# A change to a kernel

A Trainium2 kernel in Tile for eight cores. Each change is traced through the code before it is run; then its result is given, and at the end why.

## The reference

~~~python
import numpy as np
import jax
import jax.numpy as jnp
def _softmax(x, axis=-1):
    return jax.nn.softmax(x, axis=axis)
def _gelu(x):
    return jax.nn.gelu(x, approximate=True)
def _silu(x):
    return jax.nn.silu(x)
def _sigmoid(x):
    return jax.nn.sigmoid(x)
def _layernorm(x, axis=-1, eps=1e-05):
    m = jnp.mean(x, axis=axis, keepdims=True)
    v = jnp.var(x, axis=axis, keepdims=True)
    return (x - m) / jnp.sqrt(v + eps)
def _scatter_add(tgt, idx, src, axis=0):
    return tgt.at[idx].add(src)
def _segment_sum(src, seg, n):
    return jax.ops.segment_sum(src, seg, n)
kernel_name = 'mk_recurrent_d1_jaxref_r4_265dea'
def setup_float32(seed: int=0):
    np.random.seed(seed)
    _w = jnp.asarray
    def _L0_attn_setup():
        import jax, jax.numpy as jnp
        import numpy as np
        HEADS = 16
        def fenwick_mask(T):
            m = np.zeros((T, T), dtype=bool)
            for i in range(T):
                j = i + 1
                while j <= T:
                    m[i, j - 1] = True
                    j += j & -j
                step = 1
                while i - step >= 0:
                    m[i, i - step] = True
                    step *= 2
            m &= np.tril(np.ones((T, T), dtype=bool))
            return jnp.asarray(m)
        key = jax.random.key(0)
        ks = jax.random.split(key, 4)
        B, T, C = (2, 512, 256)
        x = jax.random.normal(ks[0], (B, T, C), dtype=jnp.float32)
        W_qkv = jax.random.normal(ks[1], (C, 3 * C), dtype=jnp.float32) * C ** (-0.5)
        b_qkv = jnp.zeros((3 * C,), dtype=jnp.float32)
        W_proj = jax.random.normal(ks[2], (C, C), dtype=jnp.float32) * C ** (-0.5)
        b_proj = jnp.zeros((C,), dtype=jnp.float32)
        return {'x': x, 'W_qkv': W_qkv, 'b_qkv': b_qkv, 'W_proj': W_proj, 'b_proj': b_proj}
    _L0_attn_in = _L0_attn_setup()
    def _L0_ffn_setup():
        import jax, jax.numpy as jnp
        import numpy as np
        DIM = 256
        HID = 256
        N_ROUTED = 7
        N_SHARED = 1
        TOP_K = 2
        B, S = (4, 512)
        key = jax.random.key(0)
        ks = jax.random.split(key, 8)
        sc = 0.02
        return {'x': jax.random.normal(ks[0], (B, S, DIM), jnp.float32), 'gate_w': jax.random.normal(ks[1], (N_ROUTED, DIM), jnp.float32) * sc, 'expert_bias': jnp.zeros((N_ROUTED,), jnp.float32), 'sw1': jax.random.normal(ks[2], (DIM, HID), jnp.float32) * sc, 'sb1': jnp.zeros((HID,), jnp.float32), 'sw2': jax.random.normal(ks[3], (HID, DIM), jnp.float32) * sc, 'sb2': jnp.zeros((DIM,), jnp.float32), 'rw1': jax.random.normal(ks[4], (N_ROUTED, DIM, HID), jnp.float32) * sc, 'rb1': jnp.zeros((N_ROUTED, HID), jnp.float32), 'rw2': jax.random.normal(ks[5], (N_ROUTED, HID, DIM), jnp.float32) * sc, 'rb2': jnp.zeros((N_ROUTED, DIM), jnp.float32)}
    _L0_ffn_in = _L0_ffn_setup()
    _d = {'L0_attn_x': _L0_attn_in['x'], 'L0_attn_W_qkv': _L0_attn_in['W_qkv'], 'L0_attn_b_qkv': _L0_attn_in['b_qkv'], 'L0_attn_W_proj': _L0_attn_in['W_proj'], 'L0_attn_b_proj': _L0_attn_in['b_proj'], 'L0_ffn_gate_w': _L0_ffn_in['gate_w'], 'L0_ffn_expert_bias': _L0_ffn_in['expert_bias'], 'L0_ffn_sw1': _L0_ffn_in['sw1'], 'L0_ffn_sb1': _L0_ffn_in['sb1'], 'L0_ffn_sw2': _L0_ffn_in['sw2'], 'L0_ffn_sb2': _L0_ffn_in['sb2'], 'L0_ffn_rw1': _L0_ffn_in['rw1'], 'L0_ffn_rb1': _L0_ffn_in['rb1'], 'L0_ffn_rw2': _L0_ffn_in['rw2'], 'L0_ffn_rb2': _L0_ffn_in['rb2']}
    _x0 = _d['L0_attn_x']
    _d['L0_attn_x'] = jax.random.normal(jax.random.fold_in(jax.random.key(0), 1), (8, 512, 256), dtype=_x0.dtype)
    del _x0
    return _d
def reference_float32(L0_attn_x, L0_attn_W_qkv, L0_attn_b_qkv, L0_attn_W_proj, L0_attn_b_proj, L0_ffn_gate_w, L0_ffn_expert_bias, L0_ffn_sw1, L0_ffn_sb1, L0_ffn_sw2, L0_ffn_sb2, L0_ffn_rw1, L0_ffn_rb1, L0_ffn_rw2, L0_ffn_rb2):
    def _L0_attn_ref(x, W_qkv, b_qkv, W_proj, b_proj):
        import jax, jax.numpy as jnp
        import numpy as np
        HEADS = 16
        def fenwick_mask(T):
            m = np.zeros((T, T), dtype=bool)
            for i in range(T):
                j = i + 1
                while j <= T:
                    m[i, j - 1] = True
                    j += j & -j
                step = 1
                while i - step >= 0:
                    m[i, i - step] = True
                    step *= 2
            m &= np.tril(np.ones((T, T), dtype=bool))
            return jnp.asarray(m)
        B, T, C = x.shape
        H = HEADS
        Dh = C // H
        scale = Dh ** (-0.5)
        qkv = (x @ W_qkv + b_qkv).reshape(B, T, 3, H, Dh)
        qkv = jnp.transpose(qkv, (2, 0, 3, 1, 4))
        q, k, v = (qkv[0], qkv[1], qkv[2])
        attn = jnp.einsum('bhtd,bhsd->bhts', q, k) * scale
        mask = fenwick_mask(T)
        attn = jnp.where(mask[None, None], attn, -jnp.inf)
        attn = jax.nn.softmax(attn, axis=-1)
        out = jnp.einsum('bhts,bhsd->bhtd', attn, v)
        out = jnp.transpose(out, (0, 2, 1, 3)).reshape(B, T, C)
        return out @ W_proj + b_proj
    def _L0_ffn_ref(x, gate_w, expert_bias, sw1, sb1, sw2, sb2, rw1, rb1, rw2, rb2):
        import jax, jax.numpy as jnp
        import numpy as np
        DIM = 256
        HID = 256
        N_ROUTED = 7
        N_SHARED = 1
        TOP_K = 2
        B, S = (4, 512)
        b, s, d = x.shape
        xf = x.reshape(-1, d)
        sh = jax.nn.gelu(xf @ sw1 + sb1, approximate=False) @ sw2 + sb2
        sh = sh / N_SHARED
        logits = xf @ gate_w.T + jax.lax.stop_gradient(expert_bias)
        topv, topi = jax.lax.top_k(logits, TOP_K)
        w = jax.nn.softmax(topv, axis=-1)
        combine = jnp.sum(jax.nn.one_hot(topi, N_ROUTED, dtype=xf.dtype) * w[..., None], axis=1)
        h = jax.nn.gelu(jnp.einsum('td,edh->eth', xf, rw1) + rb1[:, None, :], approximate=False)
        out_e = jnp.einsum('eth,ehd->etd', h, rw2) + rb2[:, None, :]
        routed = jnp.einsum('te,etd->td', combine, out_e)
        return (sh + routed).reshape(b, s, d)
    x = L0_attn_x
    xn = _layernorm(x, axis=-1)
    s = _L0_attn_ref(xn, L0_attn_W_qkv, L0_attn_b_qkv, L0_attn_W_proj, L0_attn_b_proj)
    g = _silu(_L0_ffn_ref(xn, L0_ffn_gate_w, L0_ffn_expert_bias, L0_ffn_sw1, L0_ffn_sb1, L0_ffn_sw2, L0_ffn_sb2, L0_ffn_rw1, L0_ffn_rb1, L0_ffn_rw2, L0_ffn_rb2))
    x = x + s * g
    return x
_drawn_inputs = setup_float32
def setup_float32(seed=0):
    import zlib
    import numpy as np
    out = dict(_drawn_inputs(seed))
    spreads = {'L0_attn_b_qkv': (0.0, 0.8),
     'L0_attn_b_proj': (0.0, 0.8),
     'L0_ffn_expert_bias': (0.0, 0.699),
     'L0_ffn_sb1': (0.0, 0.8),
     'L0_ffn_sb2': (0.0, 0.307),
     'L0_ffn_rb1': (0.0, 0.8),
     'L0_ffn_rb2': (0.0, 0.451)}
    factors = {'L0_ffn_gate_w': 3.374,
     'L0_ffn_sw1': 4.221,
     'L0_ffn_sw2': 3.936,
     'L0_ffn_rw1': 5.871,
     'L0_ffn_rw2': 5.484}
    for name, (base, spread) in spreads.items():
        noise = np.random.default_rng([zlib.crc32(name.encode()), seed]).standard_normal(out[name].shape)
        drawn = base * np.exp(spread * noise) if base else spread * noise
        out[name] = jnp.asarray(drawn.astype(out[name].dtype))
    for name, factor in factors.items():
        out[name] = (out[name] * factor).astype(out[name].dtype)
    return out
def setup_inputs():
    return {k: jnp.asarray(v).astype(jnp.bfloat16) for k, v in setup_float32(0).items()}
def reference(**inputs):
    out = reference_float32(**{k: v.astype(jnp.float32) for k, v in inputs.items()})
    return jax.tree.map(lambda v: v.astype(jnp.bfloat16), out)
~~~

## The kernel

This version passes the check below.

~~~python
import concourse.bass as bass
import concourse.tile as tile
from concourse import mybir
from concourse.libnrt import (
    PhysicalAddress,
    get_dma_mask_from_physical,
    logical_to_physical_core_id,
)
from concourse.masks import make_identity
F32 = mybir.dt.float32
BF16 = mybir.dt.bfloat16
AF = mybir.ActivationFunctionType
ALU = mybir.AluOpType
AX = mybir.AxisListType
PSUM = bass.MemoryType.PSUM
DRAM = bass.MemoryType.DRAM
DIAGS = [0, 1, 2, 4, 8, 16, 32, 64, 128, 256]
ND = 10
NEG = -1.0e30
POOL_PRODUCTS = [(0, 0), (0, 1), (1, 9), (1, 0), (1, 1)]
def input_shard_spec():
    return {"L0_attn_x": (("core_a", "core_b", "hbm"), None, None)}
def kernel(tc: tile.TileContext, ins: dict, outs: list) -> None:
    nc = tc.nc
    V, A, P, T, S = nc.vector, nc.scalar, nc.gpsimd, nc.tensor, nc.sync
    x_d = ins["L0_attn_x"]
    wqkv_d, bqkv_d = ins["L0_attn_W_qkv"], ins["L0_attn_b_qkv"]
    wp_d, bp_d = ins["L0_attn_W_proj"], ins["L0_attn_b_proj"]
    gate_d, eb_d = ins["L0_ffn_gate_w"], ins["L0_ffn_expert_bias"]
    sw1_d, sb1_d = ins["L0_ffn_sw1"], ins["L0_ffn_sb1"]
    sw2_d, sb2_d = ins["L0_ffn_sw2"], ins["L0_ffn_sb2"]
    rw1_d, rb1_d = ins["L0_ffn_rw1"], ins["L0_ffn_rb1"]
    rw2_d, rb2_d = ins["L0_ffn_rw2"], ins["L0_ffn_rb2"]
    out_d = outs[0]
    with (
        tc.tile_pool(name="const", bufs=1) as cp,
        tc.tile_pool(name="work", bufs=1) as wp,
        tc.tile_pool(name="rot", bufs=2) as rp,
        tc.tile_pool(name="dram", bufs=1, space=DRAM) as dp,
        tc.tile_pool(name="psg", bufs=3, space=PSUM) as pg,
        tc.tile_pool(name="psh", bufs=3, space=PSUM) as ph,
        tc.tile_pool(name="pso", bufs=2, space=PSUM) as po,
        tc.manual_schedule(
            engines={
                mybir.EngineType.Activation,
                mybir.EngineType.DVE,
                mybir.EngineType.Pool,
                mybir.EngineType.SP,
                mybir.EngineType.PE,
            }
        ),
    ):
        x = wp.tile([128, 4, 256], BF16, name="x")
        xv = x_d[0].rearrange("(b p) c -> p b c", p=128)
        grow = cp.tile([14, 128], BF16, name="grow")
        rows = cp.tile([20, 128], BF16, name="rows")
        wqkv = cp.tile([128, 2, 768], BF16, name="wqkv")
        wqkv_v = wqkv_d.rearrange("(k p) n -> p k n", p=128)
        w1 = cp.tile([128, 16, 256], BF16, name="w1")
        w2 = cp.tile([128, 16, 256], BF16, name="w2")
        wpr = cp.tile([128, 2, 256], BF16, name="wpr")
        bvb = cp.tile([128, 2], BF16, name="bvb")
        rw1v = rw1_d.rearrange("e (k p) h -> p (e k) h", p=128)
        rw2v = rw2_d.rearrange("e (k p) h -> p (e k) h", p=128)
        S.dma_start(out=x[:, 0:2], in_=xv[:, 0:2])
        S.dma_start(out=x[:, 2:4], in_=xv[:, 2:4])
        S.dma_start(out=grow[:], in_=gate_d.rearrange("e (k p) -> (e k) p", p=128))
        S.dma_start(out=wqkv[:, 0], in_=wqkv_v[:, 0])
        S.dma_start(out=wqkv[:, 1], in_=wqkv_v[:, 1])
        v_dr = dp.tile([528, 256], BF16, name="v_dr")
        warm = cp.tile([128, 512], BF16, name="warm")
        V.memset(warm[:], 0.0)
        S.dma_start(out=v_dr[0:16], in_=warm[0:16, 0:256])
        S.dma_start(out=rows[0:4], in_=bqkv_d[0:512].rearrange("(r p) -> r p", p=128))
        S.dma_start(out=w1[:, 14:16], in_=sw1_d.rearrange("(k p) h -> p k h", p=128))
        S.dma_start(out=w1[:, 0:6], in_=rw1v[:, 0:6])
        S.dma_start(out=w1[:, 6:14], in_=rw1v[:, 6:14])
        S.dma_start(out=w2[:, 14:16], in_=sw2_d.rearrange("(k p) h -> p k h", p=128))
        with nc.allow_non_contiguous_dma("256 bias elements"):
            for a in range(2):
                S.dma_start(
                    out=bvb[:, a : a + 1],
                    in_=bqkv_d[512:768].rearrange("(h a d o) -> a d h o", a=2, d=8, o=1)[a],
                )
        for a in range(2):
            S.dma_start(
                out=wpr[:, a], in_=wp_d.rearrange("(h a d) c -> a d h c", a=2, d=8)[a]
            )
        b2 = cp.tile([128, 4, 256], BF16, name="b2")
        V.memset(b2[:], 0.0)
        bp = cp.tile([128, 256], BF16, name="bp")
        S.dma_start(out=bp[:], in_=bp_d[:].partition_broadcast(128))
        S.dma_start(out=w2[:, 0:14], in_=rw2v[:, 0:14])
        for b in range(4):
            S.dma_start(out=b2[b:28:4, b], in_=rb2_d[:, :])
            S.dma_start(out=b2[28 + b : 29 + b, b], in_=sb2_d[:].rearrange("(o c) -> o c", o=1))
        ident = cp.tile([128, 128], BF16, name="ident")
        V.memset(ident[:], 0.0)
        P.affine_select(
            out=ident[:],
            in_=ident[:],
            pattern=[[-1, 128]],
            compare_op=ALU.not_equal,
            fill=1.0,
            base=0,
            channel_multiplier=1,
        )
        ident = ident[:]
        ebias = cp.tile([128, 7], BF16, name="ebias")
        P.dma_start(out=ebias[:], in_=eb_d[:].partition_broadcast(128))
        P.dma_start(out=rows[4:18], in_=rb1_d.rearrange("e (k p) -> (e k) p", p=128))
        P.dma_start(out=rows[18:20], in_=sb1_d[:].rearrange("(k p) -> k p", p=128))
        eps = cp.tile([128, 1], F32, name="eps")
        V.memset(eps[:], 1e-5)
        dummy = cp.tile([128, 1], F32, name="dummy")
        A.activation(out=dummy[:], in_=eps[:], func=AF.Sqrt)
        ones = cp.tile([128, 128], BF16, name="ones")
        V.memset(ones[:], 1.0)
        kT = wp.tile([128, 2, 768], BF16, name="kT")
        V.memset(kT[:, :, 0:256], 0.0)
        vs = wp.tile([128, 8, 4, 256], BF16, name="vs")
        V.memset(vs[0:64, 6:8, 0, :], 0.0)
        L = wp.tile([128, 4, 8], F32, name="L")
        comb = wp.tile([128, 8, 4], BF16, name="comb")
        V.memset(L[:], NEG)
        combT = wp.tile([128, 128], BF16, name="combT")
        V.memset(combT[:], 0.0)
        V.memset(comb[:], 1.0)
        warm_ps = ph.tile([128, 512], F32, name="warm_ps", tag="h")
        for _ in range(5):
            T.matmul(warm_ps[:], lhsT=warm[:, 0:128], rhs=warm[:], start=True, stop=True)
        hsel = cp.tile([128, 8], BF16, name="hsel")
        P.memset(hsel[:], 1.0)
        P.affine_select(
            out=hsel[:], in_=hsel[:], pattern=[[-16, 8]], compare_op=ALU.is_ge,
            fill=0.0, base=0, channel_multiplier=1,
        )
        P.affine_select(
            out=hsel[:], in_=hsel[:], pattern=[[16, 8]], compare_op=ALU.is_ge,
            fill=0.0, base=15, channel_multiplier=-1,
        )
        maskn = cp.tile([128, 2, ND, 16], BF16, name="maskn")
        P.memset(maskn[:], 0.0)
        for i, d in enumerate(DIAGS):
            if d == 0:
                continue
            if d >= 128:
                P.memset(maskn[:, 0 : (2 if d == 256 else 1), i], NEG)
            else:
                P.affine_select(
                    out=maskn[:, 0, i],
                    in_=maskn[:, 0, i],
                    pattern=[[0, 16]],
                    compare_op=ALU.is_ge,
                    fill=NEG,
                    base=-d,
                    channel_multiplier=1,
                )
        stats = wp.tile([128, 4, 6], F32, name="stats")
        mv = wp.tile([128, 4, 2], F32, name="mv")
        rstd = wp.tile([128, 4], F32, name="rstd")
        xn = wp.tile([128, 4, 256], BF16, name="xn")
        xT = wp.tile([128, 2, 512], BF16, name="xT")
        xnT = wp.tile([128, 2, 512], BF16, name="xnT")
        cols = cp.tile([128, 20], F32, name="cols")
        gT = cp.tile([128, 7, 2], BF16, name="gT")
        bv = cp.tile([128, 2], F32, name="bv")
        xT_ps = po.tile([128, 2, 512], BF16, name="xT_ps", tag="f")
        for b in range(4):
            for k in range(2):
                T.transpose(
                    xT_ps[:, k, b * 128 : (b + 1) * 128], x[:, b, k * 128 : (k + 1) * 128], ident
                )
        g_ps = po.tile([128, 14], BF16, name="g_ps", tag="f")
        T.transpose(g_ps[:], grow[:], ident[0:14, 0:14])
        T.matmul(warm_ps[:], lhsT=warm[:, 0:128], rhs=warm[:], start=True, stop=True)
        rsd = [slice(0, 2), slice(2, 4)]
        def root(g):
            A.activation(out=rstd[:, rsd[g]], in_=mv[:, rsd[g], 1], func=AF.Sqrt, bias=eps[:])
        def normalize(g):
            V.reciprocal(out=rstd[:, rsd[g]], in_=rstd[:, rsd[g]])
            for b in (2 * g, 2 * g + 1):
                V.tensor_scalar(
                    out=xn[:, b],
                    in0=x[:, b],
                    scalar1=mv[:, b, 0:1],
                    scalar2=rstd[:, b : b + 1],
                    op0=ALU.subtract,
                    op1=ALU.mult,
                )
        def transpose_xn(g):
            xnT_ps = pg.tile([128, 2, 256], BF16, name="xnT_ps", tag="g")
            for b in range(2):
                for k in range(2):
                    T.transpose(
                        xnT_ps[:, k, b * 128 : (b + 1) * 128],
                        xn[:, g * 2 + b, k * 128 : (k + 1) * 128],
                        ident,
                    )
            V.tensor_copy(out=xnT[:, :, g * 256 : (g + 1) * 256], in_=xnT_ps[:])
        V.bn_stats(out=stats[:, 0], in_=x[:, 0])
        V.bn_stats(out=stats[:, 1], in_=x[:, 1])
        V.bn_aggr(out=mv[:, 0], in_=stats[:, 0])
        V.bn_aggr(out=mv[:, 1], in_=stats[:, 1])
        root(0)
        V.bn_stats(out=stats[:, 2], in_=x[:, 2])
        normalize(0)
        V.bn_stats(out=stats[:, 3], in_=x[:, 3])
        V.bn_aggr(out=mv[:, 2], in_=stats[:, 2])
        V.bn_aggr(out=mv[:, 3], in_=stats[:, 3])
        A.copy(out=xT[:, 0], in_=xT_ps[:, 0])
        A.copy(out=gT[:].rearrange("p e k -> p (e k)"), in_=g_ps[:])
        A.copy(out=xT[:, 1], in_=xT_ps[:, 1])
        root(1)
        transpose_xn(0)
        normalize(1)
        lg_ps = po.tile([128, 5, 7], F32, name="lg_ps", tag="f")
        for b in range(4):
            for k in range(2):
                T.matmul(
                    lg_ps[:, b],
                    lhsT=xT[:, k, b * 128 : (b + 1) * 128],
                    rhs=gT[:, :, k],
                    start=k == 0,
                    stop=k == 1,
                )
        for k in range(2):
            T.matmul(lg_ps[:, 4], lhsT=ones[:], rhs=gT[:, :, k], start=k == 0, stop=k == 1)
        lg = wp.tile([128, 5, 7], F32, name="lg")
        r1 = wp.tile([128, 4, 7], F32, name="r1")
        r2 = wp.tile([128, 4, 7], F32, name="r2")
        m8 = wp.tile([128, 4, 8], F32, name="m8")
        th = wp.tile([128, 4], F32, name="th")
        wt = wp.tile([128, 4], F32, name="wt")
        bc47 = lambda ap: ap.unsqueeze(2).to_broadcast([128, 4, 7])
        A.copy(out=lg[:], in_=lg_ps[:])
        A.activation(out=dummy[:], in_=eps[:], func=AF.Gelu)
        P.tensor_tensor(
            out=r1[:],
            in0=lg[:, 4].unsqueeze(1).to_broadcast([128, 4, 7]),
            in1=bc47(mv[:, :, 0]),
            op=ALU.mult,
        )
        P.tensor_tensor(out=r1[:], in0=lg[:, 0:4], in1=r1[:], op=ALU.subtract)
        P.tensor_tensor(out=r1[:], in0=r1[:], in1=bc47(rstd[:]), op=ALU.mult)
        P.tensor_tensor(
            out=L[:, :, 0:7],
            in0=r1[:],
            in1=ebias[:].unsqueeze(1).to_broadcast([128, 4, 7]),
            op=ALU.add,
        )
        qT = wp.tile([128, 2, 512], BF16, name="qT")
        cols_ps = po.tile([128, 20], BF16, name="cols_ps", tag="f")
        T.transpose(cols_ps[:], rows[:], ident[0:20, 0:20])
        def project_v(h):
            ps = ph.tile([128, 2, 256], F32, name="v_ps", tag="h")
            for j in range(2):
                b = h * 2 + j
                for k in range(2):
                    T.matmul(
                        ps[:, j],
                        lhsT=xnT[:, k, b * 128 : (b + 1) * 128],
                        rhs=wqkv[:, k, 512:768],
                        start=k == 0,
                        stop=k == 1,
                    )
            return ps
        def keep_v(h, ps):
            A.copy(
                out=vs[:, 0, h * 2 : h * 2 + 2].rearrange("p j (d h) -> p j d h", h=16),
                in_=ps[:].rearrange("p j (h d) -> p j d h", d=16),
            )
        def project_qk(which, h):
            first = which == h == 0
            ps = (ph if first else pg).tile(
                [128, 2, 256], F32, name="qk_ps", tag="h" if first else "g"
            )
            for a in range(2):
                for k in range(2):
                    c0 = which * 256 + a * 128
                    T.matmul(
                        ps[:, a],
                        lhsT=wqkv[:, k, c0 : c0 + 128],
                        rhs=xnT[:, k, h * 256 : (h + 1) * 256],
                        start=k == 0,
                        stop=k == 1,
                    )
            for a in range(2):
                bcol = cols[:, which * 2 + a : 1 + which * 2 + a]
                if which == 0:
                    A.activation(
                        out=qT[:, a, h * 256 : (h + 1) * 256],
                        in_=ps[:, a],
                        func=AF.Identity,
                        bias=bcol,
                    )
                else:
                    V.tensor_scalar(
                        out=kT[:, a, (h + 1) * 256 : (h + 2) * 256],
                        in0=ps[:, a],
                        scalar1=bcol,
                        scalar2=None,
                        op0=ALU.add,
                    )
        v0 = project_v(0)
        V.tensor_copy(out=cols[:], in_=cols_ps[:])
        transpose_xn(1)
        for b in range(4):
            V.max(out=m8[:, b], in_=L[:, b])
        V.tensor_tensor(out=th[:], in0=m8[:, :, 0], in1=m8[:, :, 1], op=ALU.subtract)
        V.tensor_tensor(out=r1[:], in0=L[:, :, 0:7], in1=bc47(m8[:, :, 0]), op=ALU.is_ge)
        V.tensor_tensor(out=r2[:], in0=L[:, :, 0:7], in1=bc47(m8[:, :, 1]), op=ALU.is_ge)
        project_qk(0, 0)
        project_qk(1, 0)
        A.activation(out=th[:], in_=th[:], func=AF.Tanh, scale=0.5)
        P.tensor_scalar(
            out=wt[:], in0=th[:], scalar1=-0.5, scalar2=0.5, op0=ALU.mult, op1=ALU.add
        )
        P.tensor_tensor(out=r1[:], in0=r1[:], in1=bc47(th[:]), op=ALU.mult)
        P.tensor_tensor(out=r2[:], in0=r2[:], in1=bc47(wt[:]), op=ALU.mult)
        P.tensor_tensor(out=comb[:, 0:7].rearrange("p e b -> p b e"), in0=r1[:], in1=r2[:], op=ALU.add)
        P.tensor_copy(out=bv[:], in_=bvb[:])
        keep_v(0, v0)
        project_qk(0, 1)
        project_qk(1, 1)
        keep_v(1, project_v(1))
        def shift_v(i):
            d = DIAGS[i]
            if d <= 16:
                S.dma_start(
                    out=vs[:, i],
                    in_=v_dr[16 - d : 528 - d].rearrange("(b p) c -> p b c", p=128),
                )
            else:
                S.dma_start(out=vs[d:128, i], in_=vs[0 : 128 - d, 0])
                S.dma_start(out=vs[0:d, i, 1:4], in_=vs[128 - d : 128, 0, 0:3])
        sc = []
        for g in range(2):
            sc_g = pg.tile([128, 2, ND, 16], F32, name="sc", tag="g")
            sc.append(sc_g)
        T.matmul(
            sc[0][:].rearrange("p b d h -> p (b d h)"),
            lhsT=ident,
            rhs=maskn[:].rearrange("p b d h -> p (b d h)"),
            start=True,
            stop=False,
            skip_group_check=True,
        )
        prods = {}
        def product(g, i):
            d = DIAGS[i]
            lo = max(g * 256, d // 128 * 128)
            hi = (g + 1) * 256
            on_pool = (g, i) in POOL_PRODUCTS
            pr = rp.tile([128, 2, 256], BF16, name="pr", tag="prp" if on_pool else "pr", bufs=8)
            (P if on_pool else V).tensor_tensor(
                out=pr[:, :, 0 : hi - lo],
                in0=qT[:, :, lo:hi],
                in1=kT[:, :, 256 + lo - d : 256 + hi - d],
                op=ALU.mult,
            )
            prods[g, i] = pr, lo, hi
        def score(g, i):
            if (g, i) not in prods:
                product(g, i)
            pr, lo, hi = prods[g, i]
            for b in range(lo // 128, hi // 128):
                for a in range(2):
                    T.matmul(
                        sc[g][:, b - g * 2, i, a * 8 : (a + 1) * 8],
                        lhsT=pr[:, a, b * 128 - lo : (b + 1) * 128 - lo],
                        rhs=hsel[:],
                        start=g > 0,
                        stop=True,
                        skip_group_check=True,
                    )
        hT = wp.tile([128, 8, 2, 512], BF16, name="hT")
        bc = wp.tile([128, 7, 512], BF16, name="bc")
        def first_layer(e, j, act=True, keep=False):
            ps = (pg if keep else ph).tile(
                [128, 512], F32, name="h_ps", tag="g" if keep else "h"
            )
            for k in range(2):
                T.matmul(
                    ps[:],
                    lhsT=w1[:, 2 * e + k, j * 128 : (j + 1) * 128],
                    rhs=xnT[:, k],
                    start=k == 0,
                    stop=k == 1,
                )
            if act:
                activate(e, j, ps)
            return ps
        def activate(e, j, ps):
            bcol = 18 if e == 7 else 4 + 2 * e
            A.activation(
                out=hT[:, e, j], in_=ps[:], func=AF.Gelu, bias=cols[:, bcol + j : bcol + j + 1]
            )
        def gate(e, engine):
            engine.tensor_tensor(
                out=hT[:, e],
                in0=hT[:, e],
                in1=bc[:, e].unsqueeze(1).to_broadcast([128, 2, 512]),
                op=ALU.mult,
            )
        sxs = []
        def before_exp(g):
            mx = rp.tile([128, 2, 16], F32, name="mx", tag="mx")
            V.tensor_reduce(
                out=mx[:], in_=sc[g][:].rearrange("p b d h -> p b h d"), axis=AX.X, op=ALU.max
            )
            sx = rp.tile([128, 2, ND, 16], F32, name="sx", tag="sx")
            V.tensor_tensor(
                out=sx[:],
                in0=sc[g][:],
                in1=mx[:].unsqueeze(2).to_broadcast([128, 2, ND, 16]),
                op=ALU.subtract,
            )
            sxs.append(sx)
        for i in POOL_PRODUCTS:
            product(*i)
        cT_ps = po.tile([32, 128], BF16, name="cT_ps", tag="f")
        comb_dr = dp.tile([7, 512], BF16, name="comb_dr")
        S.dma_start(out=v_dr[16:528].rearrange("(b p) c -> p b c", p=128), in_=vs[:, 0])
        T.transpose(cT_ps[:], comb[:].rearrange("p e b -> p (e b)"), ident)
        A.copy(out=combT[0:32], in_=cT_ps[:])
        S.dma_start(out=comb_dr[:].rearrange("e (b t) -> (e b) t", b=4), in_=combT[0:28])
        shift_v(7)
        shift_v(6)
        def load_bc(lo, hi):
            S.dma_start(
                out=bc[:, lo:hi].rearrange("p e t -> p (e t)"),
                in_=comb_dr[lo:hi].rearrange("e t -> (e t)").partition_broadcast(128),
            )
        first_layer(7, 0)
        first_layer(7, 1)
        load_bc(0, 3)
        shift_v(1)
        shift_v(2)
        shift_v(3)
        shift_v(4)
        shift_v(5)
        load_bc(3, 5)
        load_bc(5, 7)
        first_layer(0, 0)
        for g in range(2):
            for i in (2, 3, 4, 5, 6, 7, 8):
                product(g, i)
        for i in (2, 3, 0, 1):
            score(0, i)
        first_layer(0, 1)
        for i in (4, 5, 6):
            score(0, i)
        first_layer(1, 0)
        score(0, 7)
        score(0, 8)
        before_exp(0)
        score(1, 9)
        first_layer(1, 1)
        for i in (2, 3, 4, 0):
            score(1, i)
        late0 = first_layer(2, 0, False)
        for i in (5, 6, 1, 7, 8):
            score(1, i)
        before_exp(1)
        late = first_layer(2, 1, False)
        gate(0, V)
        gate(1, P)
        wn = wp.tile([128, 4, ND, 16], BF16, name="wn")
        for g in range(2):
            A.activation(out=sxs[g][:], in_=sxs[g][:], func=AF.Exp, scale=0.25)
        activate(2, 0, late0)
        activate(2, 1, late)
        gate(2, P)
        def after_exp(g):
            sx = sxs[g]
            sm = rp.tile([128, 2, 16], F32, name="sm", tag="sm")
            V.tensor_reduce(
                out=sm[:], in_=sx[:].rearrange("p b d h -> p b h d"), axis=AX.X, op=ALU.add
            )
            V.reciprocal(out=sm[:], in_=sm[:])
            V.tensor_tensor(
                out=wn[:, g * 2 : g * 2 + 2],
                in0=sx[:],
                in1=sm[:].unsqueeze(2).to_broadcast([128, 2, ND, 16]),
                op=ALU.mult,
            )
        av_all = []
        avT = wp.tile([128, 2, 512], BF16, name="avT")
        tsls = [slice(b * 128, (b + 1) * 128) for b in range(4)]
        far = {}
        def far_values(b):
            fp = rp.tile([128, 2, 256], BF16, name="fp", tag="fp")
            for n, back in enumerate((1, 2)):
                P.tensor_tensor(
                    out=fp[:, n].rearrange("p (d h) -> p d h", h=16),
                    in0=vs[:, 0, b - back].rearrange("p (d h) -> p d h", h=16),
                    in1=wn[:, b, 8 + n].unsqueeze(1).to_broadcast([128, 16, 16]),
                    op=ALU.mult,
                )
            far[b] = [fp[:, 0], fp[:, 1]]
        def near_values(b, i0):
            i1 = i0 + 4
            if i0 == 0:
                prods[b] = rp.tile([128, ND, 256], BF16, name="prod", tag="prod", bufs=4)
            prod = prods[b]
            v4 = lambda ap: ap.rearrange("p i (d h) -> p i d h", h=16)
            V.tensor_tensor(
                out=v4(prod[:, i0:i1]),
                in0=v4(vs[:, i0:i1, b]),
                in1=wn[:, b, i0:i1].unsqueeze(2).to_broadcast([128, 4, 16, 16]),
                op=ALU.mult,
            )
        def end_values(b):
            prod = prods[b]
            V.tensor_tensor(out=prod[:, 0:4], in0=prod[:, 0:4], in1=prod[:, 4:8], op=ALU.add)
            terms = [prod[:, i] for i in range(4)] + far.get(b, [])
            for i, back in ((8, 1), (9, 2)):
                if b >= back and b not in far:
                    terms.append(prod[:, i])
                    V.tensor_tensor(
                        out=prod[:, i].rearrange("p (d h) -> p d h", h=16),
                        in0=vs[:, 0, b - back].rearrange("p (d h) -> p d h", h=16),
                        in1=wn[:, b, i].unsqueeze(1).to_broadcast([128, 16, 16]),
                        op=ALU.mult,
                    )
            prods[b] = terms
        def weighted_values(b):
            near_values(b, 0)
            near_values(b, 4)
            end_values(b)
        def sum_values(b):
            terms = prods[b]
            ps = (ph if b else pg).tile(
                [128, 2, 128], F32, name="av_ps", tag="h" if b else "g"
            )
            for a in range(2):
                for n, term in enumerate(terms):
                    T.matmul(
                        ps[:, a],
                        lhsT=term[:, a * 128 : (a + 1) * 128],
                        rhs=ident,
                        start=n == 0,
                        stop=n == len(terms) - 1,
                    )
            av_all.append(ps)
        def keep_sums(b):
            for a in range(2):
                A.activation(
                    out=avT[:, a, tsls[b]], in_=av_all[b][:, a], func=AF.Identity, bias=bv[:, a : a + 1]
                )
        s_banks = []
        def seed(n):
            A.copy(
                out=s_banks[n][:].rearrange("p (j c) -> p j c", j=2),
                in_=bp[:].unsqueeze(1).to_broadcast([128, 2, 256]),
            )
        def s_part(b):
            return s_banks[b % 2][:, b // 2 * 256 : (b // 2 + 1) * 256]
        def project_out(b):
            for a in range(2):
                T.matmul(
                    s_part(b),
                    lhsT=avT[:, a, tsls[b]],
                    rhs=wpr[:, a],
                    start=False,
                    stop=a == 1,
                    skip_group_check=True,
                )
        o = wp.tile([128, 4, 256], BF16, name="o")
        every = wp.tile([128, 4, 8, 256], BF16, name="every")
        f_all = []
        def open_second(h):
            f_ps = po.tile([128, 2, 256], F32, name="f_ps", tag="f")
            f_all.append(f_ps)
            for j in range(2):
                T.matmul(
                    f_ps[:, j],
                    lhsT=combT[:],
                    rhs=b2[:, h + 2 * j],
                    start=j == 0,
                    stop=False,
                    skip_group_check=True,
                )
        def second_layer(experts, blocks):
            for e in experts:
                for b in blocks:
                    for j in range(2):
                        T.matmul(
                            f_all[b % 2][:, b // 2],
                            lhsT=hT[:, e, j, tsls[b]],
                            rhs=w2[:, 2 * e + j],
                            start=False,
                            stop=e == 4 and j == 1,
                            skip_group_check=True,
                        )
        def finish_block(b):
            gl = rp.tile([128, 256], F32, name="gl", tag="gl")
            A.activation(out=gl[:], in_=f_all[b % 2][:, b // 2], func=AF.Silu)
            sg = rp.tile([128, 256], BF16, name="sg", tag="sg")
            V.tensor_tensor(out=sg[:], in0=s_part(b), in1=gl[:], op=ALU.mult)
            V.tensor_tensor(out=o[:, b], in0=sg[:], in1=x[:, b], op=ALU.add)
        every_block = range(4)
        open_second(0)
        open_second(1)
        second_layer((7,), every_block)
        for j in range(2):
            s_banks.append(first_layer(3, j, keep=True))
        second_layer((0,), every_block)
        first_layer(4, 0)
        after_exp(0)
        near_values(0, 0)
        after_exp(1)
        near_values(0, 4)
        end_values(0)
        gate(3, P)
        second_layer((1,), (0,))
        first_layer(4, 1)
        gate(4, P)
        second_layer((1,), (1,))
        seed(0)
        first_layer(5, 0)
        second_layer((1,), (2,))
        first_layer(5, 1)
        second_layer((1,), (3,))
        first_layer(6, 0)
        first_layer(6, 1)
        sum_values(0)
        keep_sums(0)
        A.activation(out=dummy[:], in_=eps[:], func=AF.Silu)
        second_layer((2,), every_block)
        weighted_values(1)
        far_values(2)
        far_values(3)
        gate(5, V)
        gate(6, V)
        sum_values(1)
        keep_sums(1)
        second_layer((3, 5, 6, 4), (0,))
        project_out(0)
        weighted_values(2)
        finish_block(0)
        seed(1)
        second_layer((3, 5, 6, 4), (1,))
        project_out(1)
        sum_values(2)
        near_values(3, 0)
        finish_block(1)
        keep_sums(2)
        near_values(3, 4)
        end_values(3)
        second_layer((3, 5, 6, 4), (2,))
        project_out(2)
        finish_block(2)
        sum_values(3)
        keep_sums(3)
        second_layer((3, 5, 6, 4), (3,))
        project_out(3)
        finish_block(3)
        out_v = out_d.rearrange("r (b p) c -> b p r c", p=128)
        with tc.collective(
            replica_groups=[list(range(8))], shared_outs=[every[:]], sems=4
        ) as cc:
            for arm in tc.SwitchCoreId([mybir.EngineType.Pool, mybir.EngineType.SP], n=128):
                rank = arm.logical % 8
                lead = logical_to_physical_core_id(
                    arm.logical - rank, arm.node_id_4, trn_type="TRN2"
                )
                pa = PhysicalAddress.from_phys(lead)
                if rank == 0:
                    cc.wait_entry_barrier(synchronizes=[every[:]])
                for b in range(4):
                    if rank:
                        cc.remote_dma(
                            every[:, b, rank],
                            o[:, b],
                            remote_sem=cc.sems[b],
                            pid=pa.pnc,
                            routing_id=pa.rid,
                            dma_engine_mask=get_dma_mask_from_physical(arm.pa.phys, lead),
                        )
                    else:
                        total = 0
                        for r in range(1, 8):
                            src = logical_to_physical_core_id(
                                arm.logical + r, arm.node_id_4, trn_type="TRN2"
                            )
                            total += get_dma_mask_from_physical(src, lead).bit_count()
                        S.dma_start(out=out_v[b, :, 0], in_=o[:, b])
                        cc.wait_inc(cc.sems[b], total, acquire=[every[:, b]])
                        S.dma_start(out=out_v[b, :, 1:8], in_=every[:, b, 1:8])
~~~

## The check

Each version is built for the chip and then run in the instruction-level simulator with its race detector on. The run must end, and the outputs must be finite and agree with the reference within bounds. A version can fail by a data race, a semaphore race, a deadlock, NaN or inf, wrong values, a read of memory that it has not written, or a refusal by the build. The simulator fills memory that was never written with NaN and refuses most reads of bytes that still belong to an earlier tile. Tile gives a tile its slot at its first write; tiles of one tag take their slots in the order in which the code first writes them, while other ready work may be reordered; a deadlock over slots is found when the kernel is built.

## Change 1, to the kernel above

~~~diff
--- before.py
+++ after.py
@@ -86,14 +86,14 @@
             S.dma_start(
                 out=wpr[:, a], in_=wp_d.rearrange("(h a d) c -> a d h c", a=2, d=8)[a]
             )
-        b2 = cp.tile([128, 4, 256], BF16, name="b2")
+        b2 = cp.tile([128, 256], BF16, name="b2")
         V.memset(b2[:], 0.0)
         bp = cp.tile([128, 256], BF16, name="bp")
         S.dma_start(out=bp[:], in_=bp_d[:].partition_broadcast(128))
+        for b in range(4):
+            S.dma_start(out=b2[b:28:4], in_=rb2_d[:, :])
+        S.dma_start(out=b2[28:32], in_=sb2_d[:].partition_broadcast(4))
         S.dma_start(out=w2[:, 0:14], in_=rw2v[:, 0:14])
-        for b in range(4):
-            S.dma_start(out=b2[b:28:4, b], in_=rb2_d[:, :])
-            S.dma_start(out=b2[28 + b : 29 + b, b], in_=sb2_d[:].rearrange("(o c) -> o c", o=1))
         ident = cp.tile([128, 128], BF16, name="ident")
         V.memset(ident[:], 0.0)
         P.affine_select(
@@ -123,8 +123,10 @@
         L = wp.tile([128, 4, 8], F32, name="L")
         comb = wp.tile([128, 8, 4], BF16, name="comb")
         V.memset(L[:], NEG)
-        combT = wp.tile([128, 128], BF16, name="combT")
-        V.memset(combT[:], 0.0)
+        combT = wp.tile([32, 128], BF16, name="combT")
+        combB = wp.tile([128, 4, 128], BF16, name="combB")
+        V.memset(combB[:], 0.0)
+        bsel = cp.tile([32, 4], BF16, name="bsel")
         V.memset(comb[:], 1.0)
         warm_ps = ph.tile([128, 512], F32, name="warm_ps", tag="h")
         for _ in range(5):
@@ -139,6 +141,12 @@
             out=hsel[:], in_=hsel[:], pattern=[[16, 8]], compare_op=ALU.is_ge,
             fill=0.0, base=15, channel_multiplier=-1,
         )
+        P.memset(bsel[:], 0.0)
+        for e in range(8):
+            P.affine_select(
+                out=bsel[:], in_=bsel[:], pattern=[[-1, 4]], compare_op=ALU.not_equal,
+                fill=1.0, base=-4 * e, channel_multiplier=1,
+            )
         maskn = cp.tile([128, 2, ND, 16], BF16, name="maskn")
         P.memset(maskn[:], 0.0)
         for i, d in enumerate(DIAGS):
@@ -423,7 +431,7 @@
         comb_dr = dp.tile([7, 512], BF16, name="comb_dr")
         S.dma_start(out=v_dr[16:528].rearrange("(b p) c -> p b c", p=128), in_=vs[:, 0])
         T.transpose(cT_ps[:], comb[:].rearrange("p e b -> p (e b)"), ident)
-        A.copy(out=combT[0:32], in_=cT_ps[:])
+        A.copy(out=combT[:], in_=cT_ps[:])
         S.dma_start(out=comb_dr[:].rearrange("e (b t) -> (e b) t", b=4), in_=combT[0:28])
         shift_v(7)
         shift_v(6)
@@ -464,6 +472,12 @@
             score(1, i)
         before_exp(1)
         late = first_layer(2, 1, False)
+        P.tensor_tensor(
+            out=combB[0:32],
+            in0=combT[:].unsqueeze(1).to_broadcast([32, 4, 128]),
+            in1=bsel[:].unsqueeze(2).to_broadcast([32, 4, 128]),
+            op=ALU.mult,
+        )
         gate(0, V)
         gate(1, P)
         wn = wp.tile([128, 4, ND, 16], BF16, name="wn")
@@ -570,15 +584,16 @@
         o = wp.tile([128, 4, 256], BF16, name="o")
         every = wp.tile([128, 4, 8, 256], BF16, name="every")
         f_all = []
-        def open_second(h):
+        for h in range(2):
             f_ps = po.tile([128, 2, 256], F32, name="f_ps", tag="f")
             f_all.append(f_ps)
+        def second_bias(h):
             for j in range(2):
                 T.matmul(
                     f_ps[:, j],
-                    lhsT=combT[:],
-                    rhs=b2[:, h + 2 * j],
-                    start=j == 0,
+                    lhsT=combB[:, h + 2 * j],
+                    rhs=b2[:],
+                    start=False,
                     stop=False,
                     skip_group_check=True,
                 )
@@ -590,7 +605,7 @@
                             f_all[b % 2][:, b // 2],
                             lhsT=hT[:, e, j, tsls[b]],
                             rhs=w2[:, 2 * e + j],
-                            start=False,
+                            start=e == 7 and j == 0 and b < 2,
                             stop=e == 4 and j == 1,
                             skip_group_check=True,
                         )
@@ -601,11 +616,11 @@
             V.tensor_tensor(out=sg[:], in0=s_part(b), in1=gl[:], op=ALU.mult)
             V.tensor_tensor(out=o[:, b], in0=sg[:], in1=x[:, b], op=ALU.add)
         every_block = range(4)
-        open_second(0)
-        open_second(1)
         second_layer((7,), every_block)
         for j in range(2):
             s_banks.append(first_layer(3, j, keep=True))
+        second_bias(0)
+        second_bias(1)
         second_layer((0,), every_block)
         first_layer(4, 0)
         after_exp(0)
~~~

### Trace

1. Hunks in order.
 - `b2` goes from [128, 4, 256] to [128, 256], and its DMAs move ahead of the `w2[:, 0:14]` load.
 - `combT` shrinks to [32, 128]. `combB` [128, 4, 128] and `bsel` [32, 4] are new, and the zero memset moves to `combB`.
 - `bsel` is built on Pool by a memset and eight `affine_select`s.
 - The copy of `cT_ps` now writes `combT[:]`.
 - A Pool multiply fills `combB[0:32]` ahead of the gates.
 - `open_second` becomes a loop that creates two `f_ps` tiles (tag "f", pool `po`, two slots) plus a function `second_bias`.
 - `start` moves to expert 7's matmuls.
 - The bias calls move after `first_layer(3, j, keep=True)`.

2. `b2`. `V.memset(b2[:], 0.0)` writes all 128 partitions, then `b2[b:28:4]` takes `rb2_d`. For b=0 the rows are 0, 4, ..., 24, seven rows for seven experts; for b=3 they are 3, 7, ..., 27. So row 4e+b holds `rb2[e]`. `b2[28:32]` takes four copies of `sb2`. Rows 32 to 127 stay zero. Source and destination are [7, 256] and [4, 256], so the shapes agree, and every byte is written before a matmul reads it.

3. `bsel`. The test is p - i - 4e not equal to 0, with fill 1.0. At e=0, entries (0,0) to (3,3) become 1; at e=3, p = 12 + i; at e=7, p = 28 + i. So `bsel[p, i]` is 1 exactly where p mod 4 = i. The memset runs first on the same engine, and Tile orders the in-place chain. The operands are in SBUF, which Pool can access.

4. `combT`. `cT_ps` is [32, 128] and `combT` is [32, 128], so the copy covers the tile. Its rows are 4e+b, because the transpose takes `comb[:].rearrange("p e b -> p (e b)")`. Rows 28 to 31 are the 1.0 that the memset left in `comb[:, 7]`. The DMA still reads `combT[0:28]`, all of it written.

5. `combB`. Is any of it read unwritten? `V.memset(combB[:], 0.0)` covers 128 partitions, and the Pool multiply then overwrites partitions 0 to 31 with `combT[p, t] * bsel[p, b]`. Shapes are [32, 4, 128] on all three operands, with broadcasts of step 0. For block b only rows 4e+b survive, so `combB[:, b].T @ b2` is the sum over e of comb times `rb2[e]`, plus `sb2`: the correct bias for block b. The operands are SBUF tiles, so the rule of the Trainium skill's PSUM page that Pool cannot access PSUM is not touched.

6. Space. Per partition, `b2` falls from 2048 to 512 bytes, `combB` adds 1024 and `bsel` adds 8 before padding. The total does not grow.

7. Start flags. With e=7 the loop runs b=0..3, j=0..1. (b=0, j=0) starts bank `f_all[0]`, columns 0 to 255; j=1 accumulates there. (b=1, j=0) does the same for `f_all[1]`. At b=2 `start` is False, with output `f_all[0][:, 1]`. Does that add to stale PSUM? The skill's PSUM page says a first matmul of a group clears the written bits over the whole 2 KiB bank for the quadrants written; here that is all four quadrants. Columns 256 to 511 thus have clear bits, so b=2, j=0 overwrites and j=1 accumulates. b=3 is alike in `f_all[1]`. No later call has e == 7, so no later start clears a partial sum. The seed is sound.

8. Slots of tag "f". The two new tiles are created before use, but a slot is taken at first write: `f_all[0]` at (e=7, b=0), `f_all[1]` at (e=7, b=1). The last two users of the tag before them, `cols_ps` and `cT_ps`, are read by `V.tensor_copy(out=cols[:]...)` and `A.copy(out=combT[:]...)`, both earlier in the code. No cycle results.

9. Waits of PE. `second_layer((7,), ...)` needs `hT[:, 7]`, `w2[:, 14:16]` and both "f" slots. `second_bias` needs `combB`, whose multiply sits on Pool before `gate(1, P)` and depends on `combT`, `bsel` and the early memset. None of these waits for the second layer, so no deadlock follows.

10. Which bank does `second_bias` write? Its output operand is `f_ps[:, j]`. In the removed `open_second(h)`, `f_ps` was assigned inside the function, so each call had its own tile. Now the function assigns no `f_ps`; the name is looked up in the enclosing `kernel` when the call runs. The loop `for h in range(2): f_ps = po.tile(...)` leaves that name at the second tile. No later printed line assigns `f_ps` in `kernel` again. So `f_ps` is `f_all[1]` in both calls.

11. By hand. `second_bias(0)`: j=0 adds the bias of block 0 (`combB[:, 0]`) into `f_all[1][:, 0]`, the part of block 1; j=1 adds that of block 2 into `f_all[1][:, 1]`, the part of block 3. `second_bias(1)`: blocks 1 and 3 receive their own biases in those same places. The bits there were set by expert 7, so all four writes accumulate. `f_all[0]` receives nothing.

12. Effect. `finish_block(0)` and `finish_block(2)` read `f_all[0]` with no `rb2` or `sb2` term; blocks 1 and 3 carry the biases of two tokens. Is the bias too small to matter? `setup_float32` redraws `L0_ffn_rb2` with spread 0.451 and `L0_ffn_sb2` with 0.307, so the missing term is about 0.4 to 0.5 per element. It goes through `Silu` and multiplies the attention result, so the output shifts by tenths for many elements, beyond bfloat16 rounding.

13. Remaining risk: does this misdirected write make a race or an unwritten read? The writes are PE instructions into a live bank, before `finish_block` reads it, and Tile orders that read by the tile's accesses. `f_all[0]` is fully written by expert 7, so it holds finite numbers. Nothing in it is NaN.

14. Weighing. Masks, bias rows, start flags, slots and waits hold. The one fault is the late lookup of `f_ps`, certain on every schedule: both bias calls should land in `f_all[1]`, and the run should end with finite but wrong outputs in all four blocks.

Verdict before the run: it gives wrong values (chance of passing: 3 in 100).

### Result

The version gave wrong values.

~~~text
AssertionError: relative error 1.827475e-01 > 2e-2
assert 0.1827475482625541 < 0.02
~~~

## Trying a fix

Steps 10 and 11 found this fault: `second_bias` looks up `f_ps` late and writes `f_all[1]` in both calls. The relative error 1.827475e-01 against 2e-2 fits step 12's finite but wrong outputs. A repair must take the bank from `h`, so `f_all[h][:, j]` is the matmul's output.

~~~diff
--- before.py
+++ after.py
@@ -591,5 +591,5 @@
             for j in range(2):
                 T.matmul(
-                    f_ps[:, j],
+                    f_all[h][:, j],
                     lhsT=combB[:, h + 2 * j],
                     rhs=b2[:],
~~~

With `f_all[h][:, j]`, block h + 2j gets its own bias in the place `second_layer` uses, `f_all[b % 2][:, b // 2]`. Expert 7 has set the bits of both banks by then, so all four bias writes accumulate. No tile, slot or wait is added. The remaining risk is a second fault behind the wrong values, in the `bsel` pattern or the start flags; steps 3 and 7 hold when recounted, so that risk is small. Chance of passing: 93 in 100.

The patched version passed the check.

The pass confirms that `f_all[h][:, j]` closes the fault, and that the start flags, `bsel` and the "f" slots held in this run; none of these hunks was tested alone. It does not test a chip, since the patched version was not run on one. The patch cures the fault, adds no order and gives up no part of the change.

## Why change 1 failed

Python looks up a name that a function does not assign when the call runs, and in the enclosing function; after a loop it holds the loop's last value. Before the change, `open_second` assigned `f_ps` itself, so each call wrote its own tile.

A chip would be harmed too (not run): the wrong bank is written into the instructions, and the PSUM page of the Trainium skill says a matmul without `first_mm` adds where the bit is set.

The trace in hindsight. The trace's verdict was right, and for the right cause; steps 10 and 11 decided it. The result bears out step 12's prediction of a visible error and step 13's of finite numbers. The first failure's single error figure did not test the start flags or the slots separately; the pass of the patched version, which keeps both, agrees with steps 7 and 8. Recounted, step 12's "about 0.4 to 0.5" is a little low at the top: 0.307 combined with 0.451 times the root of the summed squared weights gives about 0.44 with equal weights and 0.55 with one weight near 1.

To carry over. When a change moves a tile's creation out of a helper function into a loop before it, check which tile the helper's free name holds at each call, since Python looks it up when the call runs and finds the loop's last one.
